# Two residual layers of group normalisation and 3x3 convolution over images

A Trainium2 kernel in raw Bass, and a series of changes to it. Each change is traced through the code, then its result is given.

The kernel runs eight windows, each one layer over one pair of images, in 86 steps: 85 steps of twelve output rows and a last one of four; layer 0 stores thirteen in its first step and three in its last. The sync engine loads statistics tiles, the scalar engine loads `x_tile` (four slots) and evicts PSUM, and the tensor engine convolves by matmuls with banded weights. The vector engine gathers statistics and folds the next window's normalisation into its weights, biases and pad values. gpsimd writes the pad columns, copies the layer 1 halo rows from one partition group to another and issues the stores. Counting semaphores such as `conv_done`, `evicted_a`, `first_halo`, `second_halo` and `pads_written` order the engines, and gpsimd also waits on its own semaphores between copies.

## The inputs

The reference program's inputs, by name, type and shape:

~~~text
x: float32 [8, 8, 1024, 1024]
L0_conv_weight: float32 [8, 8, 3, 3]
L0_conv_bias: float32 [8]
L1_conv_weight: float32 [8, 8, 3, 3]
L1_conv_bias: float32 [8]
~~~

## The kernel

This version passes the check below.

~~~python
from contextlib import ExitStack
import concourse.bass as bass
from concourse import mybir
F32 = mybir.dt.float32
ALU = mybir.AluOpType
ACT = mybir.ActivationFunctionType
AX_X = mybir.AxisListType.X
P = 128
HALF = P // 2
CH = 8
IMAGES = 8
SIDE = 1024
GROUPS = 4
GROUP_CH = CH // GROUPS
GROUP_SIZE = GROUP_CH * SIDE * SIDE
ROWS = P // CH
EPS = 1e-5
BANK = 512
KW = 3
ROWS_IN = 8
ROWS_OUT = 6
BANDS = 2
UNIT_ROWS = BANDS * ROWS_OUT
UNITS = SIDE // UNIT_ROWS
LAST = UNITS
STEPS = UNITS + 1
LAST_ROW = UNITS * UNIT_ROWS
LAST_ROWS = SIDE - LAST_ROW
LAST_MID = LAST_ROWS - 1
LAST_IN = SIDE - ROWS_IN
PAIRS = IMAGES // 2
BOTH = 2 * GROUPS
RING = 4
HEAD = 5
TRIPS = 15
TAIL = HEAD + TRIPS * RING
VALID = 16
OUT_ROWS = BANDS * ROWS_OUT * CH
STAT_ROWS = 256
X_TRIPS = TRIPS + 1
STATS = 2 * CH * SIDE // STAT_ROWS
STAT_SLOTS = 4
STAT_PARTS = STAT_ROWS * SIDE // P // BANK
PER_GROUP = STATS * STAT_PARTS // BOTH
PAIR = 2 * CH
COLS1 = VALID + CH * ROWS_OUT + VALID
INNER, TOP, BOTTOM = range(3)
FIRST, SECOND, LAST_BAND = range(3)
BLOCKS0 = (((8, 0, 1), (16, 1, 2), (32, 5, 2), (48, 3, 2)),
           ((0, 5, 2), (16, 1, 2), (32, 3, 2)),
           ((16, 5, 2), (48, 7, 1)))
PLACES = ((0, 8, 16, 24, 48, 56, 32, 40), (32, 40, 16, 24, 48, 56, 0, 8))
TAKEN_IN = (range(ROWS_IN), range(1, ROWS_IN), range(LAST_ROWS + 1))
MID_PARTS = 80
assert LAST_ROWS == 4 and TAIL <= UNITS - 18
class Window:
    def __init__(self, w, layer, pair, x_pair=None, x_each=0, x_first=0):
        self.w, self.layer, self.pair = w, layer, pair
        self.parity = w % 2
        self.image = 2 * pair
        self.x_pair, self.x_each, self.x_first = x_pair, x_each, x_first
WINDOWS = (Window(0, 0, 0, 1, 4, 0), Window(1, 0, 1, 2, 2, 0), Window(2, 1, 0, 2, 2, STATS // 2),
           Window(3, 0, 2, 3, 2, 0), Window(4, 1, 1, 3, 2, STATS // 2), Window(5, 0, 3),
           Window(6, 1, 2), Window(7, 1, 3))
def same_layer_before(win):
    return sum(v.layer == win.layer for v in WINDOWS[:win.w])
def x_tiles_before(win):
    return STATS + X_TRIPS * sum(v.x_each for v in WINDOWS[:win.w])
def x_uses_before(win, s):
    return STATS // STAT_SLOTS + X_TRIPS * sum(s < v.x_each for v in WINDOWS[:win.w])
def x_slot(win, j):
    if not win.x_each or j % (RING // win.x_each):
        return None
    return j * win.x_each // RING
class Unit:
    def __init__(self, win, b, k=0):
        self.win, self.b, self.k = win, b, k
        self.last = b == LAST
        self.n = k * RING + b
        self.kind = BOTTOM if self.last else TOP if isinstance(self.n, int) and b == 0 else INNER
        self.bank = b % 2
        at = win.w * STEPS + b
        self.slot, self.turn = at % RING, k + at // RING
        self.count = k * RING + at
        self.layer_count = k * RING + (same_layer_before(win) * STEPS + b)
        at = win.w * UNITS + b
        self.out_slot = RING if self.last else at % RING
        self.out_turn = k + at // RING
    def before(self, d):
        at = self.win.w * STEPS + self.b - d
        if at < 0:
            return None
        w, b = divmod(at, STEPS)
        return Unit(WINDOWS[w], b, self.k) if w == self.win.w else Unit(WINDOWS[w], b)
    def after(self, d):
        w, b = divmod(self.win.w * STEPS + self.b + d, STEPS)
        if w == len(WINDOWS):
            return None
        return Unit(WINDOWS[w], b, self.k) if w == self.win.w else Unit(WINDOWS[w], b)
    def out_before(self):
        if self.last:
            return Unit(WINDOWS[self.win.w - 1], LAST) if self.win.w else None
        at = self.win.w * UNITS + self.b - RING
        if at < 0:
            return None
        w, b = divmod(at, UNITS)
        return Unit(WINDOWS[w], b, self.k) if w == self.win.w else Unit(WINDOWS[w], b)
def last_stores(w):
    return sum(2 if v.layer == 0 else LAST_ROWS for v in WINDOWS[:w])
def in_order(engine, win, step):
    for b in range(HEAD):
        step(Unit(win, b), None)
    with engine.Fori(0, TRIPS) as k:
        for j in range(RING):
            step(Unit(win, HEAD + j, k), (j, k))
    for b in range(TAIL, STEPS):
        step(Unit(win, b), None)
def conv_preact_blocks(nc: bass.Bass, x: bass.AP, taps: bass.AP, bias_in: bass.AP,
                       group_sums: bass.AP, out: bass.AP):
    mid = nc.dram_tensor("mid_dram", (IMAGES, SIDE * CH, SIDE), F32).ap()
    x_rows = x.rearrange("n c h w -> (n c h) w")
    with ExitStack() as ctx:
        def sb(name, shape, dt=F32):
            return ctx.enter_context(nc.sbuf_tensor(name, shape, dt))
        def sem(name):
            return ctx.enter_context(nc.semaphore(name))
        x_tile = sb("x_tile", [P, RING, BANDS, SIDE + 2])
        out_tile = sb("out_tile", [P, RING + 1, 2, SIDE])
        stat_tile = sb("stat_tile", [P, STAT_SLOTS, STAT_PARTS * BANK])
        rows0 = sb("rows0", [P, KW + 1, HALF])
        band0 = sb("band0", [P, KW + 1, 3, HALF])
        rows1 = sb("rows1", [P, 3, KW, HALF])
        band1 = sb("band1", [P, 3, KW, COLS1])
        ident1 = sb("ident1", [P, COLS1])
        same_group = sb("same_group", [P, P])
        bias_col = sb("bias_col", [P, 2])
        one = sb("one", [P, HALF])
        own_group = sb("own_group", [P, 2, 2, BOTH])
        mid_group = sb("mid_group", [P, 3, GROUPS])
        average = sb("average", [P, P])
        wts0 = sb("wts0", [P, 2, KW, 3, HALF])
        wts1 = sb("wts1", [P, 2, 2, 3, KW, COLS1])
        bias0 = sb("bias0", [P, 2, 2, 2])
        bias1 = sb("bias1", [P, 2, 3])
        unused = sb("unused", [P, BANK])
        pad = sb("pad", [P, 2, BANDS, 2])
        ones = sb("ones", [P, BANDS, 2])
        bn_x = sb("bn_x", [P, STATS * STAT_PARTS, 6])
        bn_mid = sb("bn_mid", [P, 2, 2, STEPS * 2, 6])
        mv_x = sb("mv_x", [P, BOTH, 2])
        mv_mid = sb("mv_mid", [P, 3, 2, 2])
        share = sb("share", [P, 3, BOTH])
        mean = sb("mean", [P, BOTH])
        shift = sb("shift", [P, 3, BOTH])
        var = sb("var", [P, BOTH])
        root = sb("root", [P, BOTH])
        rstd = sb("rstd", [P, BOTH])
        newton = sb("newton", [P, BOTH])
        picked = sb("picked", [P, 2, 2, BOTH])
        own_mean = sb("own_mean", [P, 2])
        own_rstd = sb("own_rstd", [P, 2])
        taken = sb("taken", [P, 2])
        conv = ctx.enter_context(nc.psum_tensor("conv", [P, 2, 2, SIDE], F32))
        setup_loaded = sem("setup_loaded")
        SETUP = 16 * (3 * ROWS_IN + sum(len(rows) for rows in TAKEN_IN) + 2)
        bands_zeroed = sem("bands_zeroed")
        constants = sem("constants")
        CONSTANTS = 1 + 2 * (1 + ROWS_OUT) + 5 + 4 * 3
        x_loaded = [sem(f"x_loaded{s}") for s in range(RING)]
        stored = [sem(f"stored{s}") for s in range(RING)]
        stored_last = sem("stored_last")
        stat_loaded = [sem(f"stat_loaded{s}") for s in range(STAT_SLOTS)]
        stat_used = sem("stat_used")
        edge_loaded = sem("edge_loaded")
        first_halo, second_halo = sem("first_halo"), sem("second_halo")
        unit_begun, results_seen = sem("unit_begun"), sem("results_seen")
        conv_done = sem("conv_done")
        evicted_a = sem("evicted_a")
        evicted_v = sem("evicted_v")
        mid_taken = sem("mid_taken")
        mean_share, mean_summed, mean_read = sem("mean_share"), sem("mean_summed"), sem("mean_read")
        var_share, var_summed, var_read = sem("var_share"), sem("var_summed"), sem("var_read")
        root_done = sem("root_done")
        pad_known, pads_written = sem("pad_known"), sem("pads_written")
        taken_known, bias_summed = sem("taken_known"), sem("bias_summed")
        wts_ready = sem("wts_ready")
        chain = sem("chain")
        def row_in(unit, band):
            return LAST_IN if unit.last else unit.n * UNIT_ROWS + ROWS_OUT * band
        def halos_through(unit):
            return same_layer_before(unit.win) * UNITS + unit.n
        AGGREGATE, MEAN, VAR, ROOT, WEIGHTS = (TAIL + RING + d for d in (0, 5, 6, 8, 10))
        BIAS = WEIGHTS + 2
        block = ctx.enter_context(nc.Block())
        @block.sync
        def _(sp):
            def load_stat(pair, t, s, used=None):
                if used is not None:
                    sp.wait_ge(stat_used, used)
                sp.dma_start(stat_tile[:, s],
                             x_rows[bass.ds(t * STAT_ROWS + pair * (2 * CH * SIDE), STAT_ROWS), :]
                             .rearrange("(p a) w -> p (a w)", p=P)).then_inc(stat_loaded[s], 16)
            def window(win):
                def step(unit, in_loop):
                    if not in_loop and unit.b == HEAD - 1:
                        for s in range(win.x_each):
                            load_stat(win.x_pair, win.x_first + s, s,
                                      x_tiles_before(win) + s + 1 - win.x_each)
                    if in_loop and x_slot(win, in_loop[0]) is not None:
                        j, k = in_loop
                        s = x_slot(win, j)
                        load_stat(win.x_pair, k * win.x_each + (win.x_first + s + win.x_each), s,
                                  k * win.x_each + (x_tiles_before(win) + s + 1))
                in_order(sp, win, step)
            for s in range(STAT_SLOTS):
                load_stat(0, s, s)
            with sp.Fori(1, STATS // STAT_SLOTS) as k:
                for s in range(STAT_SLOTS):
                    load_stat(0, k * STAT_SLOTS + s, s, k * STAT_SLOTS + (s + 1 - STAT_SLOTS))
            for win in WINDOWS:
                window(win)
            for s in range(RING):
                sp.wait_ge(stored[s], 32 * len(range(s, len(WINDOWS) * UNITS, RING)))
            sp.wait_ge(stored_last, 16 * last_stores(len(WINDOWS)))
        @block.gpsimd
        def _(pool):
            pool.memset(rows0[:, KW, :], 0.0)
            pool.memset(ident1[:, :], 0.0)
            pool.memset(own_group[:, :, :, :], 0.0)
            pool.memset(mid_group[:, :, :], 0.0)
            pool.memset(average[:, :], 1.0 / P)
            pool.memset(one[:, :], 1.0).then_inc(constants, 1)
            made = [1]
            def alone(instruction):
                made[0] += 1
                instruction.then_inc(constants, 1)
                pool.wait_ge(constants, made[0])
            pool.wait_ge(constants, 1)
            for i in range(2):
                half = slice(HALF * i, HALF * (i + 1))
                alone(pool.affine_select(
                    rows0[half, KW].rearrange("p (t c) -> p t c", c=CH),
                    one[half, :].rearrange("p (t c) -> p t c", c=CH),
                    [[-1, ROWS_IN], [-ROWS_IN, CH]], ALU.is_equal, 0.0, 0, 1))
                for row in range(1, ROWS_OUT + 1):
                    alone(pool.affine_select(
                        ident1[half, VALID + row - 1:VALID + CH * ROWS_OUT:ROWS_OUT],
                        one[half, 0:CH], [[-1, CH]], ALU.is_equal, 0.0, -PLACES[i][row], 1))
            alone(pool.affine_select(own_group[:, 0, 0], one[:, 0:BOTH], [[-2 * ROWS_IN, BOTH]],
                                     ALU.is_ge, 0.0, 0, 1))
            alone(pool.affine_select(own_group[:, 0, 0], own_group[:, 0, 0], [[2 * ROWS_IN, BOTH]],
                                     ALU.is_ge, 0.0, 2 * ROWS_IN - 1, -1))
            alone(pool.tensor_copy(own_group[:, 0, 1], own_group[:, 0, 0]))
            pool.wait_ge(setup_loaded, SETUP)
            for i in range(2):
                alone(pool.tensor_scalar(own_group[:, 1, i, GROUPS * i:GROUPS * (i + 1)],
                                         same_group[:, 0:CH:GROUP_CH],
                                         float(ROWS * GROUP_CH), 0.0, ALU.mult, ALU.add))
            for region, steps, start, end, first, below in (
                    (0, UNITS, 0, P, VALID, VALID + OUT_ROWS),
                    (1, 1, 0, HALF // 2, PAIR, 2 * PAIR),
                    (1, 1, HALF // 2, HALF, PAIR, PAIR + CH),
                    (2, 1, 0, HALF // 2, CH, 2 * CH)):
                part = mid_group[start:end, region]
                alone(pool.tensor_scalar(part, same_group[start:end, 0:CH:GROUP_CH],
                                         float(ROWS * GROUP_CH * P * steps * SIDE / GROUP_SIZE),
                                         0.0, ALU.mult, ALU.add))
                alone(pool.affine_select(part, part, [[0, GROUPS]], ALU.is_ge, 0.0, -first, 1))
                alone(pool.affine_select(part, part, [[0, GROUPS]], ALU.is_ge, 0.0, below - 1, -1))
            def wait_for_result(unit):
                pool.wait_ge(evicted_a, unit.count + 1)
                pool.sem_inc(results_seen)
                if unit.win.layer == 1:
                    pool.wait_ge(evicted_v, unit.layer_count + 1)
                    pool.sem_inc(results_seen)
            def store(unit):
                win, slot = unit.win, unit.out_slot
                if unit.last and win.layer == 0:
                    both = mid[win.image:win.image + 2].rearrange("n r w -> r n w")
                    first = CH + UNITS * OUT_ROWS
                    for at, part, rows in ((0, PAIR, PAIR), (PAIR, 3 * PAIR, CH)):
                        pool.dma_start(both[first + at:first + at + rows],
                                       out_tile[part:part + rows, slot, :]).then_inc(stored_last, 16)
                    return
                if win.layer == 0:
                    extra = CH if isinstance(unit.n, int) and unit.n == 0 else 0
                    for i in range(2):
                        pool.dma_start(mid[win.image + i, bass.ds(unit.n * OUT_ROWS + (CH - extra),
                                                                  OUT_ROWS + extra), :],
                                       out_tile[VALID - extra:VALID + OUT_ROWS, slot, i]) \
                            .then_inc(stored[slot], 16)
                    return
                pair = out[win.image:win.image + 2].rearrange("n c r w -> (n c) r w")
                if unit.last:
                    for r in range(LAST_ROWS):
                        pool.dma_start(pair[:, LAST_ROW + r, :],
                                       out_tile[VALID + r:VALID + OUT_ROWS:ROWS_OUT, slot, 0]) \
                          .then_inc(stored_last, 16)
                    return
                for band in range(BANDS):
                    row = unit.n * UNIT_ROWS + band * ROWS_OUT
                    pool.dma_start(pair[:, bass.ds(row, ROWS_OUT), :],
                                   out_tile[VALID:VALID + OUT_ROWS, slot, band]) \
                        .then_inc(stored[slot], 16)
            pads, copied = [0], [0, 0]
            def write_pads(unit):
                pads[0] += 1
                earlier = unit.before(RING)
                if earlier is not None:
                    pool.wait_ge(conv_done, earlier.count + 1)
                pool.tensor_copy(x_tile[:, unit.slot, :, 0:SIDE + 2:SIDE + 1],
                                 pad[:, unit.win.parity]).then_inc(pads_written, 1)
            def copy_first_halo(unit):
                earlier = unit.before(1)
                pool.wait_ge(x_loaded[earlier.slot], (earlier.turn + 1) * 32)
                pool.sem_inc(results_seen)
                pool.wait_ge(pads_written, pads[0])
                pool.tensor_copy(x_tile[0:PAIR, unit.slot, :, 1:SIDE + 1],
                                 x_tile[HALF:HALF + PAIR, earlier.slot, :, 1:SIDE + 1]) \
                    .then_inc(first_halo, 1)
                if isinstance(unit.n, int):
                    copied[0] = halos_through(unit)
            def copy_second_halo(unit):
                pool.wait_ge(x_loaded[unit.slot], (unit.turn + 1) * 32)
                pool.sem_inc(results_seen)
                pool.wait_ge(pads_written, pads[0])
                pool.tensor_copy(x_tile[HALF + HALF // 2:HALF + HALF // 2 + PAIR, unit.slot, :,
                                        1:SIDE + 1],
                                 x_tile[HALF // 2:HALF // 2 + PAIR, unit.slot, :, 1:SIDE + 1]) \
                    .then_inc(second_halo, 1)
                if isinstance(unit.n, int):
                    copied[1] = halos_through(unit) + 1
            pool.wait_ge(pad_known, 1)
            for b in range(RING):
                write_pads(Unit(WINDOWS[0], b))
            for win in WINDOWS:
                def step(unit, in_loop):
                    wait_for_result(unit)
                    store(unit)
                    following = unit.after(RING)
                    if following is not None and following.b < RING and not in_loop \
                            and following.win is not win:
                        if following.b == 0:
                            pool.wait_ge(pad_known, following.win.w + 1)
                        pool.wait_ge(first_halo, copied[0])
                        pool.wait_ge(second_halo, copied[1])
                        write_pads(following)
                    following = unit.after(2)
                    if following is not None and following.win.layer == 1 and following.b:
                        copy_first_halo(following)
                    if following is not None and following.win.layer == 1 and not following.last:
                        copy_second_halo(following)
                in_order(pool, win, step)
        @block.scalar
        def _(act):
            act.dma_start(bias_col[:, :], bias_in).then_inc(setup_loaded, 16)
            act.dma_start(same_group[:, :], group_sums[:, 0, :]).then_inc(setup_loaded, 16)
            act.wait_ge(bands_zeroed, 1)
            for r in range(ROWS_IN):
                lo, hi = max(r - 1, 0), min(r + 2, ROWS_IN)
                columns = slice(CH * (lo - r + 1), CH * (hi - r + 1))
                for i in range(2):
                    act.dma_start(rows0[HALF * i + r:HALF * (i + 1):ROWS_IN, 0:KW,
                                        CH * lo:CH * hi],
                                  taps[0, :, :, columns]).then_inc(setup_loaded, 16)
                for i, kind in ((0, INNER), (0, TOP), (0, BOTTOM), (1, INNER)):
                    if r in TAKEN_IN[kind]:
                        place = HALF * i + PLACES[i][r]
                        act.dma_start(rows1[place:place + CH, kind, :, CH * lo:CH * hi],
                                      taps[1, :, :, columns]).then_inc(setup_loaded, 16)
            def evict(unit):
                win, slot, bank = unit.win, unit.out_slot, unit.bank
                act.wait_ge(conv_done, unit.count + 1)
                earlier = unit.out_before()
                if earlier is not None:
                    if unit.last:
                        act.wait_ge(stored_last, 16 * last_stores(win.w))
                    else:
                        act.wait_ge(stored[slot], unit.out_turn * 32)
                    if earlier.win.layer == 0:
                        act.wait_ge(mid_taken, earlier.layer_count + 1)
                if win.layer == 0:
                    parts = HALF if unit.last else P
                    for i in range(2):
                        last = act.activation(out_tile[0:parts, slot, i], conv[0:parts, bank, i],
                                              ACT.Identity,
                                              bias=bias0[0:parts, win.parity, int(unit.last),
                                                         i:i + 1])
                else:
                    last = act.activation(out_tile[:, slot, 0], conv[:, bank, 0], ACT.Identity,
                                          bias=bias1[:, win.parity, unit.kind:unit.kind + 1])
                last.then_inc(evicted_a, 1)
            def load(unit):
                win, slot = unit.win, unit.slot
                if win.layer == 0 and not unit.last:
                    for band in range(BANDS):
                        rows = x[win.image:win.image + 2, :, bass.ds(row_in(unit, band), ROWS_IN), :]
                        act.dma_start(x_tile[:, slot, band, 1:SIDE + 1],
                                      rows.rearrange("n c r w -> (n c) r w")) \
                            .then_inc(x_loaded[slot], 16)
                    return
                if win.layer == 0:
                    for i in range(2):
                        act.dma_start(x_tile[HALF * i:HALF * (i + 1), slot, 0, 1:SIDE + 1],
                                      x[win.image + i, :, LAST_IN:SIDE, :]) \
                            .then_inc(x_loaded[slot], 16)
                    return
                def load_rows(part, first, rows, done):
                    both = mid[win.image:win.image + 2, bass.ds(first, rows), :]
                    act.dma_start(x_tile[part:part + rows, slot, :, 1:SIDE + 1],
                                  both.rearrange("n r w -> r n w")).then_inc(done, 16)
                first = unit.n * OUT_ROWS + CH
                if unit.last:
                    load_rows(PAIR, first, PAIR, x_loaded[slot])
                    load_rows(3 * PAIR, first + PAIR, CH, x_loaded[slot])
                    return
                if unit.kind == TOP:
                    load_rows(CH, 0, CH, edge_loaded)
                load_rows(VALID, first, MID_PARTS, x_loaded[slot])
                load_rows(P - PAIR, first + MID_PARTS, PAIR, x_loaded[slot])
            def wait_for_mid(win):
                done = next(v.w for v in WINDOWS if v.layer == 0 and v.pair == win.pair) + 1
                for s in range(RING):
                    act.wait_ge(stored[s], 32 * len(range(s, done * UNITS, RING)))
                act.wait_ge(stored_last, 16 * last_stores(done))
            def take_root(n):
                act.wait_ge(var_read, n + 1)
                act.activation(root[:, :], var[:, :], ACT.Sqrt).then_inc(root_done, 1)
            for b in range(RING):
                load(Unit(WINDOWS[0], b))
            take_root(0)
            for win in WINDOWS:
                act.wait_ge(wts_ready, win.w + 1)
                def step(unit, in_loop):
                    if not in_loop and unit.b == ROOT and win.w + 1 < len(WINDOWS):
                        take_root(win.w + 1)
                    evict(unit)
                    following = unit.after(RING)
                    if following is not None:
                        if following.b == 0 and following.win.layer == 1:
                            wait_for_mid(following.win)
                        neighbour = unit.after(1)
                        if win.layer == 1 and neighbour is not None and neighbour.win is win:
                            act.wait_ge(first_halo, halos_through(neighbour))
                        load(following)
                in_order(act, win, step)
        @block.tensor
        def _(pe):
            def mean_sum(n, bank):
                pe.wait_ge(mean_share, n + 1)
                regions = 1 if WINDOWS[n].layer == 0 else 3
                for region in range(regions):
                    last = nc.tensor.matmul(conv[:, bank, 1, BANK:BANK + BOTH], average[:, :],
                                            share[:, region], start=(region == 0),
                                            stop=(region == regions - 1))
                last.then_inc(mean_summed, 1)
            def var_sum(n, bank):
                pe.wait_ge(var_share, n + 1)
                regions = 1 if WINDOWS[n].layer == 0 else 3
                for region in range(regions):
                    last = nc.tensor.matmul(conv[:, bank, 1, BANK:BANK + BOTH], average[:, :],
                                            share[:, region], start=(region == 0),
                                            stop=(region == regions - 1))
                last.then_inc(var_summed, 1)
            def own(i):
                return slice(VALID * i, VALID * i + HALF)
            def bias_sum(n, bank):
                pe.wait_ge(taken_known, n + 1)
                if WINDOWS[n].layer == 0:
                    for kind, band, layout in ((0, 0, FIRST), (0, 1, SECOND), (1, 0, LAST_BAND)):
                        for i in range(2):
                            half = slice(HALF * i, HALF * (i + 1))
                            to = conv[HALF * band:HALF * (band + 1), bank, i,
                                      BANK + kind:BANK + kind + 1]
                            for kw in range(KW):
                                last = nc.tensor.matmul(to, band0[half, kw, layout],
                                                        taken[half, 0:1], start=(kw == 0),
                                                        stop=(kw == KW - 1))
                else:
                    for kind in range(3):
                        for i in range(2):
                            to = conv[HALF * i:HALF * (i + 1), bank, 0,
                                      BANK + kind:BANK + kind + 1]
                            for kw in range(KW):
                                nc.tensor.matmul(to, band1[0:HALF, kind, kw, own(i)],
                                                 taken[0:HALF, i:i + 1], start=(kw == 0), stop=False)
                            last = nc.tensor.matmul(to, ident1[0:HALF, own(i)],
                                                    bias_col[0:HALF, 1:2], start=False, stop=True)
                last.then_inc(bias_summed, 1)
            def wait_for_bank(earlier):
                pe.wait_ge(evicted_a, earlier.count + 1)
                if earlier.win.layer == 1:
                    pe.wait_ge(evicted_v, earlier.layer_count + 1)
            def convolve(unit, read=None):
                win, slot, bank = unit.win, unit.slot, unit.bank
                pe.wait_ge(x_loaded[slot], (unit.turn + 1) * 32)
                if win.layer == 1:
                    if unit.kind == TOP:
                        pe.wait_ge(edge_loaded, 16 * (same_layer_before(win) + 1))
                    else:
                        pe.wait_ge(first_halo, halos_through(unit))
                    if not unit.last:
                        pe.wait_ge(second_halo, halos_through(unit) + 1)
                if isinstance(unit.n, int) and unit.n < RING:
                    pe.wait_ge(pads_written, win.w * RING + unit.n + 1)
                pe.sem_inc(unit_begun)
                for c in range(0, SIDE, BANK):
                    if c and read is not None:
                        pe.wait_ge(*read)
                    for kw in range(KW):
                        for half in range(1 if unit.last and win.layer else 2):
                            for middle in range(1 if unit.last and not win.layer else 2):
                                if win.layer == 0:
                                    i, band = half, middle
                                    weights = wts0[HALF * i:HALF * (i + 1), win.parity, kw,
                                                   LAST_BAND if unit.last else band]
                                    to = conv[HALF * band:HALF * (band + 1), bank, i, c:c + BANK]
                                else:
                                    band, i = half, middle
                                    weights = wts1[HALF * band:HALF * (band + 1), win.parity, i,
                                                   INNER if band else unit.kind, kw, own(i)]
                                    to = conv[HALF * i:HALF * (i + 1), bank, band, c:c + BANK]
                                last = nc.tensor.matmul(
                                    to, weights,
                                    x_tile[HALF * half:HALF * (half + 1), slot, middle,
                                           c + kw:c + kw + BANK],
                                    start=(kw == 0), stop=(kw == KW - 1))
                last.then_inc(conv_done, 1)
            pe.wait_ge(setup_loaded, SETUP)
            pe.wait_ge(constants, CONSTANTS)
            mean_sum(0, 0)
            var_sum(0, 1)
            bias_sum(0, 0)
            for win in WINDOWS:
                pe.wait_ge(wts_ready, win.w + 1)
                def step(unit, in_loop):
                    earlier = unit.before(2)
                    if earlier is not None:
                        wait_for_bank(earlier)
                    read = None
                    if not in_loop and win.w + 1 < len(WINDOWS):
                        if unit.b == MEAN:
                            mean_sum(win.w + 1, unit.bank)
                            read = mean_read, win.w + 2
                        if unit.b == VAR:
                            var_sum(win.w + 1, unit.bank)
                            read = var_read, win.w + 2
                        if unit.b == BIAS:
                            bias_sum(win.w + 1, unit.bank)
                            read = wts_ready, win.w + 2
                    convolve(unit, read)
                in_order(pe, win, step)
        @block.vector
        def _(dve):
            steps = [0]
            def after_all(instruction):
                steps[0] += 1
                return instruction.then_inc(chain, 1)
            def wait_for_all():
                dve.wait_ge(chain, steps[0])
            def take_x(t, s):
                for q in range(STAT_PARTS):
                    last = dve.bn_stats(
                        bn_x[:, bass.ds(t * STAT_PARTS + q, 1), :].rearrange("p a b -> p (a b)"),
                        stat_tile[:, s, q * BANK:(q + 1) * BANK])
                last.then_inc(stat_used, 1)
            def take_mid(unit):
                parts = HALF if unit.last else P
                dve.wait_ge(evicted_a, unit.count + 1)
                for i in range(2):
                    for h in range(SIDE // BANK):
                        last = dve.bn_stats(
                            bn_mid[0:parts, unit.win.pair % 2, i, bass.ds(unit.n * 2 + h, 1), :]
                            .rearrange("p a b -> p (a b)"),
                            out_tile[0:parts, unit.out_slot, i, h * BANK:(h + 1) * BANK])
                last.then_inc(mid_taken, 1)
            def evict(unit):
                if unit.last:
                    dve.engine_nop().then_inc(evicted_v, 1)
                    return
                win, slot, bank = unit.win, unit.out_slot, unit.bank
                dve.wait_ge(conv_done, unit.count + 1)
                earlier = unit.out_before()
                if earlier is not None:
                    dve.wait_ge(stored[slot], unit.out_turn * 32)
                    if earlier.win.layer == 0:
                        dve.wait_ge(mid_taken, earlier.layer_count + 1)
                dve.tensor_scalar(out_tile[:, slot, 1], conv[:, bank, 1],
                                  bias1[:, win.parity, INNER:INNER + 1], None, ALU.add) \
                    .then_inc(evicted_v, 1)
            def aggregate_x(g):
                return dve.bn_aggr(mv_x[:, g, :],
                                   bn_x[:, g * PER_GROUP:(g + 1) * PER_GROUP, :]
                                   .rearrange("p a b -> p (a b)"))
            def aggregate_mid(of, region, i):
                first, end = ((0, 2 * UNITS), (2 * UNITS, 2 * STEPS), (0, 2))[region]
                return dve.bn_aggr(mv_mid[:, region, i, :],
                                   bn_mid[:, of.pair % 2, i, first:end, :]
                                   .rearrange("p a b -> p (a b)"))
            def mean_shares(n):
                of = WINDOWS[n]
                wait_for_all()
                if of.layer == 0:
                    dve.tensor_copy(share[:, 0], mv_x[:, :, 0]).then_inc(mean_share, 1)
                    return
                for region in range(3):
                    for i in range(2):
                        last = dve.tensor_scalar(share[:, region, i * GROUPS:(i + 1) * GROUPS],
                                                 mid_group[:, region],
                                                 mv_mid[:, region, i, 0:1], None, ALU.mult)
                last.then_inc(mean_share, 1)
            def var_shares(n, bank):
                of = WINDOWS[n]
                dve.wait_ge(mean_summed, n + 1)
                after_all(dve.tensor_copy(mean[:, :], conv[:, bank, 1, BANK:BANK + BOTH]))
                wait_for_all()
                dve.engine_nop().then_inc(mean_read, 1)
                if of.layer == 0:
                    after_all(dve.tensor_tensor(shift[:, 0], mv_x[:, :, 0], mean[:, :],
                                                ALU.subtract))
                    wait_for_all()
                    after_all(dve.tensor_tensor(shift[:, 0], shift[:, 0], shift[:, 0], ALU.mult))
                    wait_for_all()
                    dve.tensor_tensor(share[:, 0], shift[:, 0], mv_x[:, :, 1], ALU.add) \
                       .then_inc(var_share, 1)
                    return
                for region in range(3):
                    for i in range(2):
                        own = slice(i * GROUPS, (i + 1) * GROUPS)
                        last = dve.tensor_scalar(shift[:, region, own], mean[:, own],
                                                 mv_mid[:, region, i, 0:1], None, ALU.subtract)
                after_all(last)
                wait_for_all()
                after_all(dve.tensor_tensor(shift[:, :, :], shift[:, :, :], shift[:, :, :],
                                            ALU.mult))
                wait_for_all()
                for region in range(3):
                    for i in range(2):
                        own = slice(i * GROUPS, (i + 1) * GROUPS)
                        last = dve.scalar_tensor_tensor(share[:, region, own], shift[:, region, own],
                                                        mv_mid[:, region, i, 1:2],
                                                        mid_group[:, region], ALU.add, ALU.mult)
                last.then_inc(var_share, 1)
            def variance(n, bank):
                dve.wait_ge(var_summed, n + 1)
                dve.tensor_scalar(var[:, :], conv[:, bank, 1, BANK:BANK + BOTH], EPS, None,
                                  ALU.add).then_inc(var_read, 1)
            def make_weights(n):
                win = WINDOWS[n]
                layer, parity = win.layer, win.parity
                dve.wait_ge(root_done, n + 1)
                after_all(dve.reciprocal(rstd[:, :], root[:, :]))
                wait_for_all()
                after_all(dve.tensor_tensor(newton[:, :], rstd[:, :], rstd[:, :], ALU.mult))
                wait_for_all()
                after_all(dve.tensor_tensor(newton[:, :], newton[:, :], var[:, :], ALU.mult))
                wait_for_all()
                after_all(dve.tensor_scalar(newton[:, :], newton[:, :], -0.5, 1.5, ALU.mult,
                                            ALU.add))
                wait_for_all()
                after_all(dve.tensor_tensor(rstd[:, :], rstd[:, :], newton[:, :], ALU.mult))
                wait_for_all()
                for i in range(2):
                    dve.tensor_tensor(picked[:, 0, i], own_group[:, layer, i], mean[:, :], ALU.mult)
                    dve.tensor_tensor(picked[:, 1, i], own_group[:, layer, i], rstd[:, :], ALU.mult)
                after_all(dve.engine_nop())
                wait_for_all()
                dve.tensor_reduce(own_mean[:, :], picked[:, 0], AX_X, ALU.add)
                after_all(dve.tensor_reduce(own_rstd[:, :], picked[:, 1], AX_X, ALU.add))
                wait_for_all()
                after_all(dve.tensor_scalar(taken[:, :], own_mean[:, :], -1.0, None, ALU.mult))
                wait_for_all()
                dve.tensor_tensor(taken[:, :], taken[:, :], own_rstd[:, :], ALU.mult) \
                   .then_inc(taken_known, 1)
                for i in range(2):
                    last = dve.tensor_scalar(pad[:, parity, i], ones[:, i], own_mean[:, i:i + 1],
                                             None, ALU.mult)
                last.then_inc(pad_known, 1)
                if layer == 0:
                    after_all(dve.tensor_scalar(wts0[:, parity], band0[:, 0:KW],
                                                own_rstd[:, 0:1], None, ALU.mult))
                    wait_for_all()
                    dve.tensor_tensor(wts0[:, parity, 1], wts0[:, parity, 1], band0[:, KW], ALU.add)
                else:
                    for i in range(2):
                        last = dve.tensor_scalar(wts1[:, parity, i], band1[:, :, :, :],
                                                 own_rstd[:, i:i + 1], None, ALU.mult)
                    after_all(last)
                    wait_for_all()
                    for i in range(2):
                        for kind in range(3):
                            dve.tensor_tensor(wts1[:, parity, i, kind, 1],
                                              wts1[:, parity, i, kind, 1], ident1[:, :], ALU.add)
            def make_bias(n, bank):
                win = WINDOWS[n]
                dve.wait_ge(bias_summed, n + 1)
                if win.layer == 0:
                    for kind, parts in ((0, P), (1, HALF)):
                        for i in range(2):
                            last = dve.tensor_scalar(bias0[0:parts, win.parity, kind, i:i + 1],
                                                     conv[0:parts, bank, i,
                                                          BANK + kind:BANK + kind + 1],
                                                     bias_col[0:parts, 0:1], None, ALU.add)
                else:
                    last = dve.tensor_copy(bias1[:, win.parity], conv[:, bank, 0, BANK:BANK + 3])
                last.then_inc(wts_ready, 1)
            dve.memset(rows0[:, 0:KW, :], 0.0)
            after_all(dve.memset(rows1[:, :, :, :], 0.0))
            wait_for_all()
            dve.engine_nop().then_inc(bands_zeroed, 1)
            dve.memset(band0[:, :, :, :], 0.0)
            dve.memset(band1[:, :, :, :], 0.0)
            dve.memset(ones[:, :, :], 1.0)
            after_all(dve.memset(unused[:, :], 0.0))
            wait_for_all()
            for parity in range(2):
                for i in range(2):
                    for h in range(2):
                        last = dve.bn_stats(bn_mid[HALF:P, parity, i, 2 * LAST + h, :],
                                            unused[HALF:P, :])
            after_all(last)
            with dve.Fori(0, STATS // STAT_SLOTS) as k:
                for s in range(STAT_SLOTS):
                    dve.wait_ge(stat_loaded[s], (k + 1) * 16)
                    take_x(k * STAT_SLOTS + s, s)
            dve.wait_ge(stat_used, STATS)
            for g in range(BOTH):
                last = aggregate_x(g)
            after_all(last)
            wait_for_all()
            dve.wait_ge(setup_loaded, SETUP)
            dve.wait_ge(constants, CONSTANTS)
            for layout in range(3):
                for column, row, rows in BLOCKS0[layout]:
                    dve.tensor_copy(band0[:, :, layout, column:column + CH * rows],
                                    rows0[:, :, CH * row:CH * (row + rows)])
            for kind in range(3):
                last = dve.tensor_copy(
                    band1[:, kind, :, VALID:VALID + CH * ROWS_OUT]
                    .rearrange("p k (c t) -> p k c t", t=ROWS_OUT),
                    rows1[:, kind, :, CH:CH * (ROWS_OUT + 1)].rearrange("p k (t c) -> p k c t", c=CH))
            after_all(last)
            mean_shares(0)
            var_shares(0, 0)
            variance(0, 1)
            make_weights(0)
            make_bias(0, 0)
            for win in WINDOWS:
                n = win.w + 1
                following = WINDOWS[n] if n < len(WINDOWS) else None
                def prepare(b):
                    if following is None:
                        return
                    at = b - AGGREGATE
                    if 0 <= at < 4:
                        if at == 0:
                            if following.layer == 0:
                                dve.wait_ge(stat_used, x_tiles_before(following))
                            else:
                                dve.wait_ge(mid_taken, (following.pair + 1) * STEPS)
                        if following.layer == 0:
                            for g in range(2 * at, 2 * at + 2):
                                last = aggregate_x(g)
                        elif at < 2:
                            last = aggregate_mid(following, 0, at)
                        else:
                            aggregate_mid(following, at - 1, 0)
                            last = aggregate_mid(following, at - 1, 1)
                        after_all(last)
                        if at == 3:
                            mean_shares(n)
                    if b == MEAN:
                        var_shares(n, b % 2)
                    if b == VAR:
                        variance(n, b % 2)
                    if b == WEIGHTS:
                        make_weights(n)
                    if b == BIAS:
                        make_bias(n, b % 2)
                def step(unit, in_loop):
                    if not in_loop:
                        prepare(unit.b)
                    j, k = in_loop or (unit.b - TAIL, TRIPS)
                    if 0 <= j < RING and x_slot(win, j) is not None:
                        s = x_slot(win, j)
                        dve.wait_ge(stat_loaded[s], (k + (x_uses_before(win, s) + 1)) * 16)
                        take_x(k * win.x_each + (win.x_first + s), s)
                    if win.layer:
                        evict(unit)
                    else:
                        take_mid(unit)
                in_order(dve, win, step)
def _taps(weight, np):
    return np.transpose(np.asarray(weight)[:, :, ::-1, :], (1, 3, 2, 0)).reshape(CH, KW, -1)
def _group_sums(np):
    channel, row = np.arange(P) % CH, np.arange(P) // CH
    same = (channel[:, None] // GROUP_CH) == (channel[None, :] // GROUP_CH)
    inner = (row >= 1) & (row <= ROWS - 2)
    parts = (same / (ROWS * GROUP_CH), same * inner[:, None] / GROUP_SIZE,
             same * (row == 0)[:, None] / GROUP_SIZE,
             same * (row == ROWS - 1)[:, None] / GROUP_SIZE)
    return np.ascontiguousarray(np.stack(parts, axis=1), dtype=np.float32)
def kernel(x, L0_conv_weight, L0_conv_bias, L1_conv_weight, L1_conv_bias):
    import numpy as np
    import concourse.bacc as bacc
    from concourse.bass_utils import run_bass_kernel_spmd
    biases = np.stack([np.asarray(L0_conv_bias), np.asarray(L1_conv_bias)], axis=1)
    arrays = {
        "x_dram": np.ascontiguousarray(x),
        "taps_dram": np.ascontiguousarray(np.stack([_taps(L0_conv_weight, np),
                                                    _taps(L1_conv_weight, np)])),
        "bias_dram": np.ascontiguousarray(np.tile(biases, (ROWS, 1))),
        "group_sums_dram": _group_sums(np),
    }
    nc = bacc.Bacc("TRN2", target_bir_lowering=False, num_devices=1)
    args = [nc.dram_tensor(name, a.shape, mybir.dt.from_np(a.dtype), kind="ExternalInput").ap()
            for name, a in arrays.items()]
    out = nc.dram_tensor("out_dram", (IMAGES, CH, SIDE, SIDE), F32, kind="ExternalOutput").ap()
    conv_preact_blocks(nc, *args, out)
    result = run_bass_kernel_spmd(nc, [arrays], core_ids=[0])
    return result.results[0]["out_dram"]
~~~

## The check

Each version is built for the chip and then run in the instruction-level simulator with its race detector on. The run must end, and the outputs must be finite and agree with the reference within bounds. A version can fail by a data race (a PSUM bank conflict among them), a semaphore race, a deadlock, NaN or inf, wrong values, a read of memory that it has not written, or a refusal by the build. The simulator fills memory that was never written with NaN and refuses most reads of bytes that still belong to an earlier tile.

## Change 1, to the kernel above

~~~diff
--- before.py
+++ after.py
@@ -318,8 +318,6 @@
                 pool.tensor_copy(x_tile[0:PAIR, unit.slot, :, 1:SIDE + 1],
                                  x_tile[HALF:HALF + PAIR, earlier.slot, :, 1:SIDE + 1]) \
                     .then_inc(first_halo, 1)
-                if isinstance(unit.n, int):
-                    copied[0] = halos_through(unit)
             def copy_second_halo(unit):
                 pool.wait_ge(x_loaded[unit.slot], (unit.turn + 1) * 32)
                 pool.sem_inc(results_seen)
~~~

The change deletes the lines in `copy_first_halo` that record `halos_through(unit)` in `copied[0]`, so the `first_halo` wait ahead of `write_pads` keeps the threshold 0. Two things are to be checked: whether every `copy_first_halo` touching the slot that `write_pads` fills has finished by then or uses other bytes of `x_tile`, and whether the remaining `conv_done` and `second_halo` waits supply every ordering `write_pads` needs.

`write_pads` writes columns 0 and 1025 of `x_tile` and reads `pad` on all 128 partitions. `copy_first_halo` reads and writes columns `1:SIDE + 1` only. At the first place the bytes never overlap.

For the second, take window 2, the first of layer 1. Step b = 83 issues `copy_first_halo` for b = 85, and `not following.last` keeps it from issuing a second copy. Step b = 84 waits for `second_halo` at 85, which the copy for b = 84 meets. `write_pads` waits for `conv_done` at 257; that convolution, b = 84, awaited `first_halo` at 84. `evicted_a` at 257 reaches no further. Increment 85 of `first_halo` is awaited by none of them.

The Trainium skill (GPSIMD Engine Reference) says a Q7 core starts its share of the next instruction while other cores still work. Core 0 can still be reading partitions 64 to 79 of `x_tile` when core 4 reads `pad` on the same sixteen partitions. Two cores may not read one such group at once, so the pair races.

Verdict: it fails with a data race.

Result: the version failed with a data race.

~~~text
RaceCondition: Serialization hazard (Pool instruction with Q7 core 0 reading SBUF partitions 64-79 then Pool instruction with Q7 core 4 reading SBUF partitions 64-79): the earlier instruction is Pool instruction #738 and engine Pool is only synchronized with Pool instructions through #737 when the current instruction issues; two Q7 cores both reading, or both writing, the same 16 SBUF partitions at the same time can corrupt data and hang the Pool engine (seen on trn2 hardware). Make the Pool engine wait for the earlier instruction's completion before it issues the current one.
Earlier instruction:
I-1362 :  PL TensorCopy wait:S[pads_written]>=14 out=[dt.float32@x_tile_set+2053:[[8208, 16], [1026, 2], [1, 1024]]] in=[dt.float32@x_tile_set+525313:[[8208, 16], [1026, 2], [1, 1024]]]  update:S[first_halo]++1
Current instruction:
[cut]
~~~

## Change 2, to the kernel above

~~~diff
--- before.py
+++ after.py
@@ -318,18 +318,6 @@
                 pool.tensor_copy(x_tile[0:PAIR, unit.slot, :, 1:SIDE + 1],
                                  x_tile[HALF:HALF + PAIR, earlier.slot, :, 1:SIDE + 1]) \
                     .then_inc(first_halo, 1)
-                if isinstance(unit.n, int):
-                    copied[0] = halos_through(unit)
-            def copy_second_halo(unit):
-                pool.wait_ge(x_loaded[unit.slot], (unit.turn + 1) * 32)
-                pool.sem_inc(results_seen)
-                pool.wait_ge(pads_written, pads[0])
-                pool.tensor_copy(x_tile[HALF + HALF // 2:HALF + HALF // 2 + PAIR, unit.slot, :,
-                                        1:SIDE + 1],
-                                 x_tile[HALF // 2:HALF // 2 + PAIR, unit.slot, :, 1:SIDE + 1]) \
-                    .then_inc(second_halo, 1)
-                if isinstance(unit.n, int):
-                    copied[1] = halos_through(unit) + 1
             pool.wait_ge(pad_known, 1)
             for b in range(RING):
                 write_pads(Unit(WINDOWS[0], b))
@@ -342,14 +330,13 @@
                             and following.win is not win:
                         if following.b == 0:
                             pool.wait_ge(pad_known, following.win.w + 1)
-                        pool.wait_ge(first_halo, copied[0])
-                        pool.wait_ge(second_halo, copied[1])
+                        if win.layer == 1:
+                            halo = unit if unit.last else unit.after(1)
+                            pool.wait_ge(first_halo, halos_through(halo))
                         write_pads(following)
                     following = unit.after(2)
                     if following is not None and following.win.layer == 1 and following.b:
                         copy_first_halo(following)
-                    if following is not None and following.win.layer == 1 and not following.last:
-                        copy_second_halo(following)
                 in_order(pool, win, step)
         @block.scalar
         def _(act):
@@ -418,6 +405,12 @@
                     load_rows(CH, 0, CH, edge_loaded)
                 load_rows(VALID, first, MID_PARTS, x_loaded[slot])
                 load_rows(P - PAIR, first + MID_PARTS, PAIR, x_loaded[slot])
+            def copy_second_halo(unit):
+                act.wait_ge(x_loaded[unit.slot], (unit.turn + 1) * 32)
+                act.activation(x_tile[HALF + HALF // 2:HALF + HALF // 2 + PAIR, unit.slot, :,
+                                      1:SIDE + 1],
+                               x_tile[HALF // 2:HALF // 2 + PAIR, unit.slot, :, 1:SIDE + 1],
+                               ACT.Identity).then_inc(second_halo, 1)
             def wait_for_mid(win):
                 done = next(v.w for v in WINDOWS if v.layer == 0 and v.pair == win.pair) + 1
                 for s in range(RING):
@@ -443,6 +436,9 @@
                         if win.layer == 1 and neighbour is not None and neighbour.win is win:
                             act.wait_ge(first_halo, halos_through(neighbour))
                         load(following)
+                    following = unit.after(2)
+                    if following is not None and following.win.layer == 1 and not following.last:
+                        copy_second_halo(following)
                 in_order(act, win, step)
         @block.tensor
         def _(pe):
~~~

The change moves `copy_second_halo` from the gpsimd block to the scalar block as an activation, and computes the `first_halo` threshold ahead of `write_pads` from the unit. Two things are to be checked: whether the scalar engine issues each `copy_second_halo` before any wait of its own that depends on it, and whether `halos_through(halo)` never exceeds the `first_halo` increments already issued when gpsimd waits.

Scalar step u runs `evict(unit)`, `load(following)` for u + 4, then `copy_second_halo` for u + 2. The copy waits for `x_loaded` of u + 2, whose loads step u - 2 issued. The first scalar wait that depends on the copy is the `conv_done` wait in `evict` of u + 2, two steps later. The copy for b = 0 of window 2 stands in step b = 84 of window 1. Each layer 1 window gives 85 increments, b = 0 to 84, as `convolve` counts them.

For a layer 1 window `copy_first_halo` runs once for each b from 1 to 85, so `halos_through` is the copy's ordinal. At steps 82, 83 and 84 `halo` is b + 1, copied in the step before; at 85 it is the unit itself, copied at 83. The threshold equals the increments issued.

Behind a layer 0 window, older first copies were awaited by convolutions that `conv_done` counts. `copy_first_halo` keeps its `pads_written` wait, and the scalar copy's columns 1 to 1024 miss the pads at 0 and 1025.

Verdict: it passes the check.

Result: the version passed the check.

## Change 3, to the kernel above

~~~diff
--- before.py
+++ after.py
@@ -328,8 +328,6 @@
                                         1:SIDE + 1],
                                  x_tile[HALF // 2:HALF // 2 + PAIR, unit.slot, :, 1:SIDE + 1]) \
                     .then_inc(second_halo, 1)
-                if isinstance(unit.n, int):
-                    copied[1] = halos_through(unit) + 1
             pool.wait_ge(pad_known, 1)
             for b in range(RING):
                 write_pads(Unit(WINDOWS[0], b))
~~~

The change deletes the lines in `copy_second_halo` that record `halos_through(unit) + 1` in `copied[1]`, so the `second_halo` wait ahead of `write_pads` keeps the threshold 0. Two things are to be checked: whether the `conv_done` wait in `write_pads` covers the `copy_second_halo` of the slot's earlier unit, and whether any copy still in flight touches only bytes of `x_tile` that `write_pads` does not write.

`write_pads` for b = 3 of window 2 fills slot 3. The slot's earlier unit is b = 85 of window 1, in layer 0, which has no halo copy, and `conv_done` at 172 covers its matmuls. Where the earlier unit is in layer 1, `convolve` awaited that unit's own `second_halo` count, or the unit is its window's last and has no second copy. The first place holds.

Step b = 84 of window 1 issues `copy_second_halo` for b = 0 of window 2: slot 0, columns 1 to 1024, reading partitions 32 to 47 and writing 96 to 111. Step b = 85 passes both halo waits at 0 and issues the pad write: slot 3, columns 0 and 1025. The bytes differ, but the 172 convolutions are all of layer 0, and none awaited `second_halo`.

The copy is one sixteen-partition share, carried by core 0. The Trainium skill (GPSIMD Engine Reference) says consecutive Pool instructions are no barrier between cores. Core 2 can therefore read `pad` on partitions 32 to 47 while core 0 still reads `x_tile` there. Two cores may not read one such group at once, so this is a data race.

Verdict: it fails with a data race.

Result: the version failed with a data race.

~~~text
RaceCondition: Serialization hazard (Pool instruction with Q7 core 0 reading SBUF partitions 32-47 then Pool instruction with Q7 core 2 reading SBUF partitions 32-47): the earlier instruction is Pool instruction #396 and engine Pool is only synchronized with Pool instructions through #395 when the current instruction issues; two Q7 cores both reading, or both writing, the same 16 SBUF partitions at the same time can corrupt data and hang the Pool engine (seen on trn2 hardware). Make the Pool engine wait for the earlier instruction's completion before it issues the current one.
Earlier instruction:
I-866 :  PL TensorCopy wait:S[pads_written]>=11 out=[dt.float32@x_tile_set+787969:[[8208, 16], [1026, 2], [1, 1024]]] in=[dt.float32@x_tile_set+262657:[[8208, 16], [1026, 2], [1, 1024]]]  update:S[second_halo]++1
Current instruction:
[cut]
~~~

## Change 4, to the kernel above

~~~diff
--- before.py
+++ after.py
@@ -348,8 +348,6 @@
                     following = unit.after(2)
                     if following is not None and following.win.layer == 1 and following.b:
                         copy_first_halo(following)
-                    if following is not None and following.win.layer == 1 and not following.last:
-                        copy_second_halo(following)
                 in_order(pool, win, step)
         @block.scalar
         def _(act):
~~~

The change removes the gpsimd step's call of `copy_second_halo` and leaves the function and the waits on `second_halo` in place. Two things are to be checked: whether `second_halo` still reaches each threshold that `convolve` waits for in layer 1, and whether partitions 96 to 111 of `x_tile` hold the second band's halo rows when the matmuls read them.

`convolve` runs `pe.wait_ge(second_halo, halos_through(unit) + 1)` for every layer 1 unit but a window's last. For b = 0 of window 2 that threshold is 0 + 0 + 1 = 1. The one `.then_inc(second_halo, 1)` stands in `copy_second_halo`, and the step held its call. The count stays 0, and the tensor engine stops before that unit's matmuls.

Two layer 0 windows of 86 steps have raised `conv_done` to 172. The scalar and vector `evict` of the unit both wait for 173. gpsimd's `wait_for_result` waits for `evicted_a` at 173. The sync engine waits for `stat_used` at 161; 64 + 64 + 32 = 160 tiles are taken, and the next is taken at b = 5, behind the vector engine's wait. All five engines are parked, which is a deadlock.

At the second place, `load_rows` fills partitions 16 to 95 and 112 to 127, so 96 to 111 would keep rows of a layer 0 unit. That is a second fault, but the matmuls that would read them are never issued.

Verdict: it deadlocks.

Result: the version deadlocked.

~~~text
DeadlockException: Deadlock detected!
simulate(): machine quiescent with 5 timeline(s) still parked — deadlock:
  The program has branches, so an instruction said to be still to come may never run.
  Core 0: PE is stuck at I-7166 (EventSemaphore, just before kernel.py:521): second_halo (Sem119) is 0 and must be >= 1. Nothing found on this core adds to it.
  Core 0: SP is stuck at I-15605 (FusedRegOps, just before kernel.py:200): stat_used (Sem116) is 160 and must be >= 161. DVE I-13982 (BNStats, kernel.py:561) would add 1, but comes 20 instructions after I-13924, where DVE is stuck; 11 more instructions would add to it.
[cut]
~~~

## Change 5, on top of change 2

~~~diff
--- before.py
+++ after.py
@@ -302,9 +302,7 @@
                     pool.dma_start(pair[:, bass.ds(row, ROWS_OUT), :],
                                    out_tile[VALID:VALID + OUT_ROWS, slot, band]) \
                         .then_inc(stored[slot], 16)
-            pads, copied = [0], [0, 0]
             def write_pads(unit):
-                pads[0] += 1
                 earlier = unit.before(RING)
                 if earlier is not None:
                     pool.wait_ge(conv_done, earlier.count + 1)
@@ -314,7 +312,6 @@
                 earlier = unit.before(1)
                 pool.wait_ge(x_loaded[earlier.slot], (earlier.turn + 1) * 32)
                 pool.sem_inc(results_seen)
-                pool.wait_ge(pads_written, pads[0])
                 pool.tensor_copy(x_tile[0:PAIR, unit.slot, :, 1:SIDE + 1],
                                  x_tile[HALF:HALF + PAIR, earlier.slot, :, 1:SIDE + 1]) \
                     .then_inc(first_halo, 1)
@@ -330,9 +327,6 @@
                             and following.win is not win:
                         if following.b == 0:
                             pool.wait_ge(pad_known, following.win.w + 1)
-                        if win.layer == 1:
-                            halo = unit if unit.last else unit.after(1)
-                            pool.wait_ge(first_halo, halos_through(halo))
                         write_pads(following)
                     following = unit.after(2)
                     if following is not None and following.win.layer == 1 and following.b:
~~~

The change removes the `pads` and `copied` counters, the `pads_written` wait in `copy_first_halo`, and the `first_halo` wait ahead of `write_pads`. Two things are to be checked: whether `write_pads` and `copy_first_halo` touch disjoint bytes of `x_tile` wherever no wait orders them, and whether the `conv_done` and `pads_written` waits that remain order each pad write against the matmuls that read those columns.

`write_pads` touches columns 0 and 1025 of `x_tile`, and `copy_first_halo` touches 1 to 1024. The bytes are disjoint at the first place. At the second, the pads for b = 3 of window 2 wait for `conv_done` at 172, which covers the last matmuls on slot 3, and `convolve` waits for `pads_written` at 2 * 4 + 3 + 1 = 12. Those orders hold.

What decides is gpsimd against itself. Step b = 85 of window 1 issues that pad write, then `copy_first_halo` for b = 1. The copy's only wait is `x_loaded[0]` at 44 * 32 = 1408, which counts loads. The Trainium skill (GPSIMD Engine Reference) says Pool instructions in a row do not hold one core back for another. Core 0 can read partitions 64 to 79 of `x_tile` while core 4 still reads `pad` on that group; two cores may not do so at once, so this is a data race.

At step b = 82 of window 2 the pad write also follows the copy for b = 83 unordered. That second fault comes later in the queue.

Verdict: it fails with a data race.

Result: the version failed with a data race.

~~~text
RaceCondition: Serialization hazard (Pool instruction with Q7 core 4 reading SBUF partitions 64-79 then Pool instruction with Q7 core 0 reading SBUF partitions 64-79): the earlier instruction is Pool instruction #398 and engine Pool is only synchronized with Pool instructions through #222 when the current instruction issues; two Q7 cores both reading, or both writing, the same 16 SBUF partitions at the same time can corrupt data and hang the Pool engine (seen on trn2 hardware). Make the Pool engine wait for the earlier instruction's completion before it issues the current one.
Earlier instruction:
I-854 :  PL TensorCopy wait:S[conv_done]>=172 out=[dt.float32@x_tile_set+6156:[[8208, 128], [1026, 2], [1025, 2]]] in=[dt.float32@pad_set:[[8, 128], [1, 4]]]  update:S[pads_written]++1
Current instruction:
[cut]
~~~
